# A change to a kernel

A Trainium2 kernel in raw Bass. Each change is traced through the code before it is run; then its result is given, and at the end why.

## The inputs

The reference program's inputs, by name, type and shape:

~~~text
x: float32 [1, 1024, 128]
ctx_1024: float32 [1, 6404, 128]
g_xattn: float32 [2]
g_ffn: float32 [2]
L0_xattn_Wq: float32 [128, 128]
L0_xattn_Wk: float32 [128, 128]
L0_xattn_Wv: float32 [128, 128]
L0_xattn_gru_wih: float32 [384, 128]
L0_xattn_gru_whh: float32 [384, 128]
L0_xattn_gru_bih: float32 [384]
L0_xattn_gru_bhh: float32 [384]
L0_xattn_slot_norm_w: float32 [128]
L0_xattn_input_norm_w: float32 [128]
L0_ffn_centroids: float32 [64, 128]
L0_ffn_expert_biases: float32 [64]
L0_ffn_Ws_up: float32 [128, 64]
L0_ffn_Ws_down: float32 [64, 128]
L0_ffn_W_up: float32 [64, 128, 64]
L0_ffn_W_down: float32 [64, 64, 128]
L1_xattn_Wq: float32 [128, 1024]
L1_xattn_Wkv: float32 [128, 2048]
L1_xattn_Wo: float32 [1024, 128]
L1_xattn_ln_g: float32 [128]
L1_xattn_ln_b: float32 [128]
L1_ffn_w_router: float32 [128, 8]
L1_ffn_w_gating: float32 [128, 8]
L1_ffn_w_gate: float32 [8, 128, 512]
L1_ffn_w_up: float32 [8, 128, 512]
L1_ffn_w_down: float32 [8, 512, 128]
~~~

## The kernel

This version passes the check below. Parts that the changes do not touch are left out, as marked.

~~~python
import math
import concourse.bass as bass
from concourse import mybir
from contextlib import ExitStack
FP32 = mybir.dt.float32
BF16 = mybir.dt.bfloat16
FP16 = mybir.dt.float16
ALU = mybir.AluOpType
ACT = mybir.ActivationFunctionType
AX = mybir.AxisListType
P = 128
D = 128
T = 1024
TT = T // P
M = 6404
GT = 4
G = -(-M // (P * GT))
MT = G * GT
MP = MT * P
FULL = M // P
TAIL = M - FULL * P
HEADS, DH = 16, 64
NITER = 3
SLOT_SCALE = D ** -0.5
HEAD_SCALE = DH ** -0.5
# ... lines 26 to 33 left out
CREDIT = 2
C_WIN, C_WSLOT, C_BIR, C_BIZ, C_BIN, C_BHR, C_BHZ, C_BHN, C_LNG, C_LNB = range(10)
def top(ap):
    return ap.bitcast(BF16).rearrange("p (n b) -> p b n", b=2)[:, 1, :]
def half(h):
    return slice(512 * h, 512 * h + 512)
def tile(i):
    return slice(P * i, P * i + P)
class Chain:
    def __init__(self, eng, sem, base=0):
        self.eng, self.sem, self.n = eng, sem, base
    def __call__(self, ins):
        self.n = self.n + 1
        ins.then_inc(self.sem, 1)
        self.eng.wait_ge(self.sem, self.n)
# ... lines 49 to 55 left out
def build(nc, x, ctx_rows, cols, gates, slot_w, cent_t, bias_e, wq1, wkv1, wo1, rout_w, ffn0_w, ffn1_w, out):
    with ExitStack() as stack:
# ... lines 58 to 66 left out
        k.ident_h = k.sb("ident_h", [P, P], FP16)
        k.mean_w = k.sb("mean_w", [P, P])
        k.zero_h = k.sb("zero_h", [P, 512], FP16)
# ... lines 70 to 79 left out
        k.e = k.sb("exps", [P, 2, T])
# ... lines 81 to 84 left out
        k.ps = stack.enter_context(nc.psum_tensor("ps", [P, 8, 512], FP32))
        with ExitStack() as l0:
# ... lines 87 to 91 left out
            with ExitStack() as at:
                slot_attention(k, at, slot_w)
# ... lines 94 to 114 left out
def prologue(k, scope, x, ctx_rows, cols, gates, cent_t, bias_e, rout_w):
    nc, ps = k.nc, k.ps
# ... lines 117 to 124 left out
    rn = k.sb("ctx_rn", [P, 2, GT, D], FP32, scope)
    ln = k.sb("ctx_ln", [P, 2, GT, D], FP32, scope)
# ... lines 127 to 135 left out
    def groups(eng, body):
        with eng.Fori(0, G // 2) as i:
            body(i * 2, 0)
            body(i * 2 + 1, 1)
        body(G - 1, 0)
    with nc.Block() as block:
        @block.sync
        def _(sp):
            body = ctx_rows[0, 0:FULL * P, :].rearrange("(j p) d -> p j d", p=P)
            last = ctx_rows[0, M - P:M, :]
# ... lines 146 to 148 left out
            for j in range(FULL, MT):
                sp.dma_start(rows[:, j, :], last).then_inc(ld_ctx[-1], 16)
# ... lines 151 to 155 left out
        def _(pool):
# ... lines 157 to 160 left out
            pool.tensor_copy(k.ident_h[:, :], k.ident[:, :]).then_inc(ready, 1)
# ... lines 162 to 166 left out
        def _(dve):
            chain = Chain(dve, d_ch)
            dve.memset(k.mean_w[:, :], 1.0 / D)
            dve.memset(k.zero_h[:, :], 0.0)
            dve.memset(k.eps5[:, :], 1e-5)
            chain(dve.memset(k.eps6[:, :], 1e-6))
            for c in range(MT // CH):
                dve.wait_ge(ld_ctx[c], 16 * (1 + (c == MT // CH - 1) * (MT - FULL)))
                with dve.Fori(CH * c, CH * c + CH) as j:
# ... lines 176 to 194 left out
            def rows_of(g, b):
                dve.wait_ge(pt_ready, g + 1)
                for u in range(GT):
                    j = g * GT + u
                    ins = dve.tensor_scalar(rn[:, b, u, :], rows[:, j, :], rms[:, bass.ds(j, 1)], None, ALU.mult)
                ins.then_inc(pn_ready, 1)
                dve.wait_ge(lt_ps, g + 1)
                for u in range(GT):
                    j = g * GT + u
                    ins = dve.tensor_scalar(ln[:, b, u, :], rows[:, j, :], lnr[:, bass.ds(j, 1)], lnm[:, bass.ds(j, 1)],
                                            ALU.mult, ALU.add)
                ins.then_inc(ln_ready, 1)
            def lows(g, b):
                dve.wait_ge(pth_done, g + 1)
                dve.tensor_tensor(k.ptl[:, bass.ds(g * 512, 512)], ps[:, b, :], k.pth[:, bass.ds(g * 512, 512)],
                                  ALU.subtract).then_inc(ptl_done, 1)
                dve.wait_ge(ch_done, g + 1)
                dve.tensor_tensor(k.cl[:, bass.ds(g * 512, 512)], lt[:, b, :], k.ch[:, bass.ds(g * 512, 512)],
                                  ALU.subtract).then_inc(cl_done, 1)
            rows_of(0, 0)
            with dve.Fori(0, G // 2) as i:
# ... lines 216 to 218 left out
            lows(G - 1, 0)
        @block.tensor
        def _(pe):
            pe.sem_inc(lt_ps, CREDIT)
            pe.sem_inc(pt_ready, CREDIT)
            pe.wait_ge(ready, 1)
            def turn(g, b):
                pe.wait_ge(pn_ready, g + 1)
                pe.wait_ge(ptl_done, g + 1)
                for u in range(GT):
# ... lines 229 to 232 left out
                for u in range(GT):
# ... lines 234 to 237 left out
        def _(act):
            act.sem_inc(lt_done, CREDIT)
            act.sem_inc(ptl_done, CREDIT)
            act.sem_inc(cl_done, CREDIT)
# ... lines 242 to 246 left out
            def split(g, b):
                for u in range(GT):
                    j = g * GT + u
                    act.activation(k.pn[:, j, 0:D], rows[:, j, :], ACT.Copy, scale=rms[:, bass.ds(j, 1)])
                act.wait_ge(pt_ready, g + 1 + CREDIT)
                act.activation(k.pth[:, bass.ds(g * 512, 512)], ps[:, b, :], ACT.Copy).then_inc(pth_done, 1)
                act.wait_ge(lt_ps, g + 1 + CREDIT)
                act.wait_ge(cl_done, g + 1)
                act.activation(lt[:, b, :], ps[:, 2 + b, :], ACT.Identity, bias=k.cols[:, C_LNB:C_LNB + 1],
                               scale=k.cols[:, C_LNG:C_LNG + 1]).then_inc(lt_done, 1)
                act.wait_ge(lt_done, g + 1 + CREDIT)
                act.activation(k.ch[:, bass.ds(g * 512, 512)], lt[:, b, :], ACT.Copy).then_inc(ch_done, 1)
# ... lines 259 to 264 left out
def norm_rows(k, scope, tag):
    nc, ps = k.nc, k.ps
# ... lines 267 to 270 left out
    with nc.Block() as block:
        @block.vector
        def _(dve):
# ... lines 274 to 286 left out
            for h in range(2):
                dve.wait_ge(hi_ready, h + 1)
                dve.tensor_tensor(k.xtl[:, half(h)], ps[:, h, :], k.xth[:, half(h)], ALU.subtract)
        @block.scalar
        def _(act):
            act.wait_ge(aggr_done, TT)
            act.activation(sd[:, 0, :], k.mv[:, :, 1], ACT.Sqrt, bias=k.eps5[:, :]).then_inc(sd_ready, 1)
            for h in range(2):
                act.wait_ge(turned, h + 1)
                act.activation(k.xt[:, half(h)], ps[:, h, :], ACT.Copy)
                act.activation(k.xth[:, half(h)], ps[:, h, :], ACT.Copy).then_inc(hi_ready, 1)
# ... lines 298 to 305 left out
    nc, ps = k.nc, k.ps
# ... lines 307 to 321 left out
def slot_attention(k, scope, slot_w):
    nc, ps = k.nc, k.ps
# ... lines 324 to 330 left out
    R = 4
# ... lines 332 to 335 left out
    nb = k.sb("slot_nb", [P, R, 1], FP32, scope)
# ... lines 337 to 343 left out
    s_ready, nb_ready, exp_done, el_ready, v_ready, pv_done, m_dve = (
# ... lines 345 to 347 left out
    acc = [ps[:, 4 + i // 3, (D + 1) * (i % 3):(D + 1) * (i % 3) + D + 1] for i in range(TT)]
    with nc.Block() as block:
# ... lines 350 to 354 left out
        def _(act):
            act.sem_inc(exp_done, CREDIT)
        @block.tensor
        def _(pe):
            pe.sem_inc(pv_done, R)
    with nc.Fori(0, NITER) as it:
        with nc.Block() as block:
            @block.scalar
            def _(act):
# ... lines 364 to 368 left out
                act.activation(t[2][:, :], t[1][:, :], ACT.Exp, scale=-0.5).then_inc(rs_ready, 1)
                for h in range(2):
                    act.wait_ge(q_ps, it * 2 + h + 1)
                    act.activation(t[1][:, half(h)], ps[:, 2 + h, :], ACT.Copy).then_inc(q_sb, 1)
                for h in range(2):
                    act.wait_ge(qf_ready, it * 2 + h + 1)
                    act.activation(qh[:, half(h)], t[0][:, half(h)], ACT.Copy).then_inc(qh_ready, 1)
            @block.vector
            def _(dve):
# ... lines 378 to 380 left out
                for h in range(2):
                    dve.wait_ge(qk_ps, it * 2 + h + 1)
                    dve.tensor_scalar(t[0][:, half(h)], ps[:, 4 + h, :], k.win_s[:, :], None,
                                      ALU.mult).then_inc(qf_ready, 1)
                for h in range(2):
                    dve.wait_ge(qh_ready, it * 2 + h + 1)
                    dve.tensor_tensor(ql[:, half(h)], t[0][:, half(h)], qh[:, half(h)], ALU.subtract)
            @block.tensor
            def _(pe):
                pe.wait_ge(sq_ready, it + 1)
                for h in range(2):
                    ins = pe.matmul(ps[:, h, :], k.mean_w[:, :], t[0][:, half(h)], start=True, stop=True)
                ins.then_inc(ss_ready, 1)
                pe.wait_ge(sn_ready, it + 1)
                for h in range(2):
                    pe.matmul(ps[:, 2 + h, :], wq, t[3][:, half(h)], start=True, stop=True).then_inc(q_ps, 1)
                for h in range(2):
                    pe.wait_ge(q_sb, it * 2 + h + 1)
                    pe.matmul(ps[:, 4 + h, :], wk, t[1][:, half(h)], start=True, stop=True).then_inc(qk_ps, 1)
        with nc.Block() as block:
            n0 = it * MT
            @block.tensor
            def _(pe):
                def scores(j, b):
                    pe.wait_ge(exp_done, n0 + j + 1)
                    cols_j = bass.ds(j * P, P)
                    for h in range(2):
                        pe.matmul(ps[:, 2 * b + h, :], k.pth[:, cols_j], qh[:, half(h)], start=True, stop=False)
                        pe.matmul(ps[:, 2 * b + h, :], k.pth[:, cols_j], ql[:, half(h)], start=False, stop=False)
                        ins = pe.matmul(ps[:, 2 * b + h, :], k.ptl[:, cols_j], qh[:, half(h)], start=False, stop=True)
                    ins.then_inc(s_ready, 1)
                def values(j, q):
                    pe.wait_ge(v_ready, n0 + j + 1)
                    pe.wait_ge(el_ready, n0 + j + 1)
                    for i in range(TT):
                        eh = top(e[:, q, tile(i)])
                        pe.matmul(acc[i], eh, vh[:, q, :], start=False, stop=False, skip_group_check=True)
                        pe.matmul(acc[i], eh, vl[:, q, :], start=False, stop=False, skip_group_check=True)
                        ins = pe.matmul(acc[i], el[:, q, tile(i)], vh[:, q, :], start=False, stop=False,
                                        skip_group_check=True)
                    ins.then_inc(pv_done, 1)
                for n in range(3):
                    pe.matmul(ps[:, 4 + n, :], k.zero_h[:, 0:P], k.zero_h[:, :], start=True, stop=False,
                              skip_group_check=True)
                for j in range(R - 1):
                    scores(j, j % 2)
                with pe.Fori(0, MT // R - 1) as i:
                    for q in range(R):
                        values(i * R + q, q)
                        scores(i * R + q + R - 1, (q + 1) % 2)
                for j in range(MT - R, MT):
                    values(j, j % R)
                    if j + R - 1 < MT:
                        scores(j + R - 1, (j + 1) % 2)
            @block.scalar
            def _(act):
                act.preload_act_table(ACT.Exp)
                with act.Fori(0, MT // R) as i:
                    for q in range(R):
# ... lines 440 to 442 left out
                        act.activation(e[:, q, :].rearrange("p (h n) -> p h n", h=2), ps[:, 2 * b:2 * b + 2, :],
                                       ACT.Exp, bias=nb[:, q, :], accum_out=sums[:, q, :]).then_inc(exp_done, 1)
            @block.gpsimd
            def _(pool):
                with pool.Fori(0, MT // R) as i:
                    for q in range(R):
                        pool.wait_ge(exp_done, n0 + i * R + q + 1 + CREDIT)
# ... lines 450 to 452 left out
            def _(dve):
                STEPS = 4
                def shift(j, q, n):
                    dve.wait_ge(s_ready, n0 + j + 1)
                    dve.tensor_reduce(mx[:, q, :], ps[:, 2 * (q % 2):2 * (q % 2) + 2, :], AX.XY, ALU.max).then_inc(m_dve, 1)
                    dve.wait_ge(m_dve, n + 1)
                    dve.tensor_scalar(nb[:, q, :], mx[:, q, :], -1.0, LIFT, ALU.mult, ALU.add).then_inc(nb_ready, 1)
                def scaled(j, q, n):
                    dve.wait_ge(exp_done, n0 + j + 1 + CREDIT)
# ... lines 462 to 472 left out
                with dve.Fori(0, MT // R - 1) as i:
# ... lines 474 to 483 left out
        with nc.Block() as block:
            r, z, hn_r, n_t, u_t = t[0], t[1], t[2], t[3], t[4]
            @block.vector
            def _(dve):
# ... lines 488 to 494 left out
                for i in range(TT):
                    dve.tensor_scalar(t[3][:, tile(i)], acc[i][:, 0:D], den[:, 1, i:i + 1], None,
# ... lines 497 to 509 left out
            def _(pe):
# ... lines 511 to 515 left out
                for h in range(2):
                    pe.wait_ge(ut_sb, it * 2 + h + 1)
                    pe.matmul(ps[:, 2 + h, :], wv, u_t[:, half(h)], start=True, stop=True).then_inc(up_ps, 1)
                pe.wait_ge(up_sb, it * 2 + 2)
                for h in range(2):
                    pe.matmul(ps[:, 4 + h, :], wih[2], t[2][:, half(h)], start=True, stop=True)
                    pe.matmul(ps[:, 6 + h, :], whh[2], slots[:, half(h)], start=True, stop=True)
                    for n in range(2):
                        pe.matmul(ps[:, 2 * n + h, :], wih[n], t[2][:, half(h)], start=True, stop=False)
                        ins = pe.matmul(ps[:, 2 * n + h, :], whh[n], slots[:, half(h)], start=False, stop=True)
                    ins.then_inc(gate_ps, 1)
            @block.scalar
            def _(act):
                for h in range(2):
                    act.wait_ge(ut_ps, it * 2 + h + 1)
                    act.activation(u_t[:, half(h)], ps[:, h, :], ACT.Copy,
                                   scale=k.cols[:, C_WIN:C_WIN + 1]).then_inc(ut_sb, 1)
                for h in range(2):
                    act.wait_ge(up_ps, it * 2 + h + 1)
                    act.activation(t[2][:, half(h)], ps[:, 2 + h, :], ACT.Copy).then_inc(up_sb, 1)
# ... lines 536 to 543 left out
def widen(k, scope, tag, cwt, weigh):
    nc, ps = k.nc, k.ps
    turned, hi_ready = k.sem(f"{tag}_turned"), k.sem(f"{tag}_hi")
    with nc.Block() as block:
# ... lines 548 to 553 left out
        def _(act):
            act.wait_ge(turned, 1)
            act.activation(cwt[:, 0, :].rearrange("p (h n) -> p h n", h=2), ps[:, 0:2, :], ACT.Copy).then_inc(hi_ready, 1)
# ... lines 557 to 561 left out
def top_experts(k, scope, cwt):
    nc, ps = k.nc, k.ps
# ... lines 564 to 571 left out
    with nc.Block() as block:
# ... lines 573 to 578 left out
        def _(act):
            act.wait_ge(d_ch, 1)
            act.activation(sig[:, :, :], aff, ACT.Exp, scale=-1.0).then_inc(e_ready, 1)
# ... lines 582 to 587 left out
        def _(dve):
# ... lines 589 to 602 left out
            chain(dve.tensor_reduce(total[:, 0, :], sig[:, :, :], AX.X, ALU.add))
# ... lines 604 to 609 left out
def soft_experts(k, scope, cwt):
    nc, ps = k.nc, k.ps
# ... lines 612 to 620 left out
    with nc.Block() as block:
# ... lines 622 to 628 left out
        def _(act):
            act.wait_ge(x_ready, 1)
            act.activation(prob[:, :, 0, :], logit[:, :, 0, :], ACT.Exp)
            act.activation(prob[:, :, 1, :], logit[:, :, 1, :], ACT.Exp, scale=10.0).then_inc(e_ready, 1)
# ... lines 633 to 636 left out
        def _(dve):
            chain = Chain(dve, d_ch)
            dve.wait_ge(lg_ready, 1)
            chain(dve.tensor_reduce(mx[:, :, :], lg, AX.X, ALU.max))
# ... lines 641 to 643 left out
            chain(dve.tensor_reduce(total[:, 0, :, :], prob[:, :, :, :], AX.X, ALU.add))
# ... lines 645 to 648 left out
            chain(dve.tensor_reduce(cs[:, 0, :], cw[:, :, :], AX.X, ALU.add))
# ... lines 650 to 655 left out
def experts(k, scope, tag, cwt, w_dram, gate):
    nc, ps = k.nc, k.ps
# ... lines 658 to 678 left out
    assert nch % STEP == 0
    with nc.Block() as block:
# ... lines 681 to 692 left out
        def _(pe):
            pe.sem_inc(down_done, CREDIT)
        @block.vector
        def _(dve):
            dve.sem_inc(a_ready, CREDIT)
    with nc.Block() as block:
        def bodies(eng, body):
            with eng.Fori(0, BODIES) as i:
# ... lines 701 to 703 left out
        def _(sp):
# ... lines 705 to 708 left out
            with sp.Fori(1, nch // RAW) as i:
                for r in range(RAW):
                    sp.wait_ge(wl_ready, (i - 1) * RAW + r + 1)
                    sp.dma_start(raw[:, r, :], w_dram[bass.ds(i * RAW + r, 1)].rearrange("c p n -> (c p) n")).then_inc(ld[r], 16)
# ... lines 713 to 718 left out
        def split_loop(eng, weights, halves):
# ... lines 720 to 722 left out
            with eng.Fori(0, n) as i:
# ... lines 724 to 739 left out
                    pool.wait_ge(down_done, n + 1)
                    pool.tensor_tensor(al[:, h, :], a[:, h, :], ah[:, h, :], ALU.subtract).then_inc(al_ready, 1)
            split_loop(pool, low, halves)
        @block.scalar
        def _(act):
            def high(c, r, loaded):
                act.wait_ge(ld[r], loaded)
                if not isinstance(c, int) or c >= AHEAD:
                    act.wait_ge(down_done, c * 2 - 2 * AHEAD)
                act.activation(wh[:, r, :], raw[:, r, :], ACT.Copy).then_inc(wh_ready, 1)
            def halves(c):
                for h in range(2):
                    n = c * 2 + h
                    act.wait_ge(up_ready, n + 1)
                    act.wait_ge(a_ready, n + 1)
                    act.activation(inner[:, h, :], ps[:, h, :], ACT.Silu).then_inc(in_ready, 1)
                for h in range(2):
                    n = c * 2 + h
                    act.wait_ge(a_ready, n + 1 + CREDIT)
                    act.wait_ge(down_done, n + 1)
                    act.activation(ah[:, h, :], a[:, h, :], ACT.Copy).then_inc(ah_ready, 1)
            act.preload_act_table(ACT.Silu)
            split_loop(act, high, halves)
            act.wait_ge(down_done, 2 * nch + CREDIT)
            act.activation(y[:, :].rearrange("p (h n) -> p h n", h=2), ps[:, 6:8, :], ACT.Copy)
        @block.vector
        def _(dve):
            def weigh(c, s):
                for h in range(2):
                    n = c * 2 + h
                    dve.wait_ge(in_ready, n + 1)
                    if gated:
                        dve.tensor_tensor(inner[:, h, :], inner[:, h, :], ps[:, 2 + h, :], ALU.mult).then_inc(m_ready, 1)
                        dve.wait_ge(m_ready, n + 1)
                    dve.wait_ge(down_done, n + 1)
                    dve.tensor_tensor(a[:, h, :], inner[:, h, :], ps[:, SPREAD + h, :], ALU.mult).then_inc(a_ready, 1)
            bodies(dve, weigh)
        @block.tensor
        def _(pe):
            def product(bank, w, h, first, last):
                b = w[0]
                pe.matmul(ps[:, bank, :], wh[:, b, w[1]], k.xth[:, half(h)], start=True, stop=False)
                pe.matmul(ps[:, bank, :], wh[:, b, w[1]], k.xtl[:, half(h)], start=False, stop=False)
                return pe.matmul(ps[:, bank, :], wl[:, b, w[1]], k.xth[:, half(h)], start=False, stop=True)
            def up(c, b, pick_at):
                pe.wait_ge(wl_ready, c + 1)
                for h in range(2):
                    pe.wait_ge(a_ready, c * 2 + h + 1)
                    for m in range(nw - 1):
                        product(2 * m + h, (b, slice(m * P, m * P + P)), h, True, True)
                    pe.matmul(ps[:, SPREAD + h, :], pick[:, pick_at, :], cwt[:, 0, half(h)], start=True, stop=False)
                    pe.matmul(ps[:, SPREAD + h, :], pick[:, pick_at, :], cwt[:, 1, half(h)], start=False,
                              stop=True).then_inc(up_ready, 1)
            def down(c, b):
                for h in range(2):
                    pe.wait_ge(al_ready, c * 2 + h + 1)
                    pe.matmul(ps[:, 6 + h, :], wh[:, b, down_w], ah[:, h, :], start=False, stop=False, skip_group_check=True)
                    pe.matmul(ps[:, 6 + h, :], wl[:, b, down_w], ah[:, h, :], start=False, stop=False, skip_group_check=True)
                    pe.matmul(ps[:, 6 + h, :], wh[:, b, down_w], al[:, h, :], start=False, stop=False,
                              skip_group_check=True).then_inc(down_done, 1)
            for h in range(2):
                pe.matmul(ps[:, 6 + h, :], k.zero_h[:, 0:P], k.zero_h[:, :], start=True, stop=False,
                          skip_group_check=True)
            def at(c):
                return c // CPE if gated else c
            up(0, 0, at(0))
            if gated:
                with pe.Fori(0, E1 - 1) as i:
                    for s in range(CPE):
                        up(i * CPE + s + 1, (s + 1) % RAW, i + (s + 1) // CPE)
                        down(i * CPE + s, s % RAW)
                for c in range(nch - CPE, nch - 1):
                    up(c + 1, (c + 1) % RAW, at(c + 1))
                    down(c, c % RAW)
            else:
                with pe.Fori(0, (nch - 1) // RAW) as i:
                    for s in range(RAW):
                        up(i * RAW + s + 1, (s + 1) % RAW, i * RAW + s + 1)
                        down(i * RAW + s, s % RAW)
            down(nch - 1, (nch - 1) % RAW)
# ... lines 820 to 827 stand in the diff
    LEAD = R - 1
    DVE_UNITS = [3, 7]
    POOL_UNITS = [u for u in range(GU) if u not in DVE_UNITS]
    ND = len(DVE_UNITS)
    LOW_LEAD = 2
    e = k.e[:, :, :].rearrange("p a (b n) -> p (a b) n", b=2)
    el = k.el[:, :, :].rearrange("p a (b n) -> p (a b) n", b=2)
    ka, kb = (k.sb(n, [P, 2, MP], FP16, scope) for n in ("keys_a", "keys_b"))
    v = k.sb("values", [P, 2, MT, 2 * DH + 1], FP16, scope)
    qa, qb = (k.sb(n, [P, 2, T], FP16, scope) for n in ("q_a", "q_b"))
    wqh, wql, wkh, wkl = (k.sb(n, [P, HEADS * P], FP16, scope) for n in ("wq_h", "wq_l", "wk_h", "wk_l"))
    wvh, wvl = (k.sb(n, [P, HEADS * DH], FP16, scope) for n in ("wv_h", "wv_l"))
    runmax = k.sb("run_max", [P, TT, G], FP32, scope)
    cmax = k.sb("c_max", [P, TT], FP32, scope)
# ... lines 842 to 848 stand in the diff
        with nc.Block() as block:
            @block.sync
            def _(sp):
                sp.dma_start(w[:, 0:HEADS * DH], wq1).then_inc(ld_w, 16)
                sp.dma_start(w[:, HEADS * DH:3 * HEADS * DH], wkv1).then_inc(ld_w, 16)
            @block.scalar
            def _(act):
                act.wait_ge(ld_w, 32)
                for n, hi in ((0, wqh), (1, wkh)):
                    src = w[:, n * HEADS * DH:(n + 1) * HEADS * DH].rearrange("p (h d) -> p h d", d=DH)
                    for s in range(2):
                        act.activation(hi[:, :].rearrange("p (h s d) -> p h s d", s=2, d=DH)[:, :, s, :], src,
                                       ACT.Copy).then_inc(h_ready, 1)
                act.activation(wvh[:, :], w[:, 2 * HEADS * DH:3 * HEADS * DH], ACT.Copy).then_inc(h_ready, 1)
            @block.vector
            def _(dve):
                dve.wait_ge(h_ready, 5)
                for n, hi, lo in ((0, wqh, wql), (1, wkh, wkl)):
                    src = w[:, n * HEADS * DH:(n + 1) * HEADS * DH].rearrange("p (h d) -> p h d", d=DH)
                    for s in range(2):
                        at = [x[:, :].rearrange("p (h s d) -> p h s d", s=2, d=DH)[:, :, s, :] for x in (lo, hi)]
                        dve.tensor_tensor(at[0], src, at[1], ALU.subtract)
                dve.tensor_tensor(wvl[:, :], w[:, 2 * HEADS * DH:3 * HEADS * DH], wvh[:, :], ALU.subtract)
                for b in range(2):
                    dve.tensor_copy(v[:, b, :, DH], k.mask[:, :])
                dve.wait_ge(w_ch, 2)
                for b in range(2):
                    dve.memset(kb[DH:DH + 1, b, :], 1.0)
            @block.gpsimd
            def _(pool):
                for b in range(2):
                    pool.memset(qb[DH:P, b, :], 0.0)
                    pool.memset(kb[DH:P, b, :], 0.0).then_inc(w_ch, 1)
                pool.wait_ge(w_ch, 2)
                pool.memset(cz[:, :, :], 0.0)
    side_ready, side_free, qc_ready, kh_ready, kb_ready, vh_ready, c_ready, cu_ready, c_dve = (
        k.sem(f"ap_{n}") for n in ("side_ready", "side_free", "qc", "kh", "kb", "vh", "c", "cu", "cdve"))
    s_ready, exp_done, pool_low, dve_low, pv_done, o_free, o_dve = (
        k.sem(f"am_{n}") for n in ("s", "exp", "pool_low", "dve_low", "pv", "o_free", "odve"))
    with nc.Block() as block:
        @block.scalar
        def _(act):
            act.sem_inc(exp_done, R)
        @block.tensor
        def _(pe):
# ... lines 894 to 909 stand in the diff
            with eng.Fori(0, HEADS // 2 - 1) as hp:
                run(hp * 2, 0, hp * 2 + 1, 1)
                run(hp * 2 + 1, 1, hp * 2 + 2, 0)
            run(HEADS - 2, 0, HEADS - 1, 1)
            run(HEADS - 1, 1, None, 0)
        Q_USE, K_USE, V_USE = 0, 2, 3
        V_STEP, K_STEP = 2, 5
        USE_OF = {0: 0, 1: 1, 2: 3, 3: 4, 4: 5, 5: 7, 6: 8, 7: 9}
        GV_USE, GK_USE = 2, 6
        def maxima_of(u, last):
            if not last:
# ... lines 921 to 927 stand in the diff
                pe.wait_ge(side_free, n * USES + use + 1)
# ... lines 929 to 954 stand in the diff
                    pe.wait_ge(dve_low, h * (G * ND) + g * ND + DVE_UNITS.index(u) + 1)
                else:
                    pe.wait_ge(pool_low, h * (G * (GU - ND)) + g * (GU - ND) + POOL_UNITS.index(u) + 1)
                j = g * GT + u // 2
                for i in range(GT):
                    o = acc[:, u % 2, i, :]
                    eh = top(e[:, u % R, tile(i)])
                    pe.matmul(o, eh, v[:, hb, j, 0:DH + 1], start=False, stop=False, skip_group_check=True)
                    pe.matmul(o[:, 0:DH], eh, v[:, hb, j, DH + 1:2 * DH + 1], start=False, stop=False, skip_group_check=True)
                    ins = pe.matmul(o, el[:, u % R, tile(i)], v[:, hb, j, 0:DH + 1], start=False, stop=False,
                                    skip_group_check=True)
                ins.then_inc(pv_done, 1)
            def start(h, hb, n, nb):
                if n is not None:
                    at = bass.ds(n * P, P)
                    for c in range(2):
                        o = ps[:, bank(c), :]
# ... lines 972 to 1053 stand in the diff
                        pool.tensor_tensor(el[:, u % R, :], e[:, u % R, :], top(e[:, u % R, :]),
                                           ALU.subtract).then_inc(pool_low, 1)
# ... lines 1056 to 1071 stand in the diff
                    for c in range(2):
                        dve.wait_ge(qc_ready, n * 2 + c + 1)
# ... lines 1074 to 1082 stand in the diff
                        dve.wait_ge(exp_done, h * UNITS + g * GU + w + 1 + R)
# ... lines 1084 to 1099 stand in the diff
                        rows = slice(MT - GT, MT)
# ... lines 1101 to 1108 stand in the diff
                    dve.reciprocal(rec[:, :, :], acc[:, :, :, DH]).then_inc(o_dve, 1)
                    dve.wait_ge(o_dve, h + 1)
                    for a in range(2):
                        ins = dve.tensor_tensor(att[:, a, :, bass.ds(h * DH, DH)], acc[:, a, :, 0:DH],
                                                rec[:, a, :].unsqueeze(2).to_broadcast([P, GT, DH]), ALU.mult)
                    ins.then_inc(o_free, 1)
            walk(dve, start, group, stop)
    output_projection(k, att, wo1)
def output_projection(k, att, wo1):
    nc, ps = k.nc, k.ps
    NCK = HEADS * DH // P
    wo = k.ch[:, 0:NCK * P * 2].bitcast(FP32).rearrange("p (c d) -> p c d", c=NCK)
    at = k.e
    ld, turned, copied, y_ready = (k.sem(f"wo_{n}") for n in ("ld", "turned", "copied", "y"))
    with nc.Block() as block:
        @block.sync
        def _(sp):
            sp.dma_start(wo, wo1.rearrange("(c p) d -> p c d", p=P)).then_inc(ld, 16)
        @block.tensor
        def _(pe):
            for n in range(2):
                pe.matmul(ps[:, 4 + n, :], k.zero_h[:, 0:P], k.zero_h[:, :], start=True, stop=False, skip_group_check=True)
            def turn(c):
                if c >= 2:
                    pe.wait_ge(copied, c - 1)
                for i in range(TT):
                    ins = pe.transpose(ps[:, 2 * (c % 2) + i // GT, tile(i % GT)], att[:, i // GT, i % GT, tile(c)], k.ident[:, :])
                ins.then_inc(turned, 1)
            turn(0)
            pe.wait_ge(ld, 16)
            for c in range(NCK):
                if c + 1 < NCK:
                    turn(c + 1)
                pe.wait_ge(copied, c + 1)
                for i in range(TT):
                    ins = pe.matmul(ps[:, 4 + i // GT, tile(i % GT)], at[:, c % 2, tile(i)], wo[:, c, :],
                                    start=False, stop=False, skip_group_check=True)
            ins.then_inc(y_ready, 1)
        @block.scalar
        def _(act):
            for c in range(NCK):
                act.wait_ge(turned, c + 1)
                b = c % 2
                act.activation(at[:, b, :].rearrange("p (h n) -> p h n", h=2), ps[:, 2 * b:2 * b + 2, :],
                               ACT.Copy).then_inc(copied, 1)
        @block.vector
        def _(dve):
            dve.wait_ge(y_ready, 1)
            rows = k.x[:, :, :].rearrange("p (a i) d -> p a (i d)", a=2)
            dve.scalar_tensor_tensor(out=rows, in0=ps[:, 4:6, :], scalar=k.tg[:, 2:3], in1=rows, op0=ALU.mult, op1=ALU.add)
def kernel(**inputs):
    import numpy as np
    import concourse.bacc as bacc
    from concourse import mybir as my
    from concourse.bass_utils import run_bass_kernel_spmd as run
    a = {n: np.asarray(v) for n, v in inputs.items()}
    f = np.float32
    x = np.ascontiguousarray(a["x"])
    bih, bhh = (a[f"L0_xattn_gru_{n}"].reshape(3, 128) for n in ("bih", "bhh"))
    arrays = {
        "x": x,
        "ctx": np.ascontiguousarray(a["ctx_1024"]),
        "cols": np.ascontiguousarray(np.stack(
            [a["L0_xattn_input_norm_w"], a["L0_xattn_slot_norm_w"], *bih, *bhh, a["L1_xattn_ln_g"], a["L1_xattn_ln_b"]], 1)),
        "gates": np.ascontiguousarray(np.broadcast_to(
            np.stack([a["g_xattn"], a["g_ffn"]], 1).reshape(1, 4), (128, 4))),
        "slot_w": np.ascontiguousarray(np.concatenate(
            [a["L0_xattn_Wq"].T, a["L0_xattn_Wk"], a["L0_xattn_Wv"].T, a["L0_xattn_gru_wih"].T, a["L0_xattn_gru_whh"].T], 1)),
        "cent_t": np.ascontiguousarray(a["L0_ffn_centroids"].T),
        "bias_e": np.ascontiguousarray(np.broadcast_to(a["L0_ffn_expert_biases"][None], (128, 64))),
        "wq1": np.ascontiguousarray(a["L1_xattn_Wq"]),
        "wkv1": np.ascontiguousarray(a["L1_xattn_Wkv"]),
        "wo1": np.ascontiguousarray(a["L1_xattn_Wo"]),
        "rout_w": np.ascontiguousarray(np.concatenate([a["L1_ffn_w_router"], a["L1_ffn_w_gating"]], 1)),
    }
    up = a["L0_ffn_W_up"].reshape(32, 2, 128, 64).transpose(0, 2, 1, 3).reshape(32, 128, 128)
    dn = a["L0_ffn_W_down"].reshape(32, 128, 128)
    w0 = np.zeros((33, 128, 256), f)
    w0[:32, :, :128], w0[:32, :, 128:] = up, dn
    w0[32, :, :64], w0[32, :64, 128:] = a["L0_ffn_Ws_up"], a["L0_ffn_Ws_down"]
# ... lines 1189 to 1199 left out
~~~

## The check

Each version is built for the chip and then run in the instruction-level simulator with its race detector on. The run must end, and the outputs must be finite and agree with the reference within bounds. A version can fail by a data race, a semaphore race, a deadlock, NaN or inf, wrong values, a read of memory that it has not written, or a refusal by the build. The simulator fills memory that was never written with NaN and refuses most reads of bytes that still belong to an earlier tile.

## Change 1, to the kernel above

~~~diff
--- before.py
+++ after.py
@@ -820,8 +820,12 @@
     residual(k, f"{tag}_res", y, gate)
 def cross_attention(k, scope, wq1, wkv1, wo1):
     nc, ps = k.nc, k.ps
+    NB = 3
+    O_BANK, SIDE_BANK = NB, NB + 2
     START, GUSES = 4, TT + 2
-    USES = START + G * TT + (G - 1) * 2 + 2
+    C_USE = START + G * TT + (G - 1) * 2
+    USES = -(-(C_USE + 2) // NB) * NB
+    assert (G - 1) % NB == 0
     GU = 2 * GT
     UNITS = G * GU
     R = 4
@@ -842,7 +846,7 @@
     cz = k.sb("c_spread", [P, TT, P], FP16, scope)
     rec = k.sb("o_rec", [P, 2, GT], FP32, scope)
     att = k.sb("att_rows", [P, 2, GT, HEADS * DH], FP32, scope)
-    acc = ps[:, 4:6, 0:GT * (DH + 1)].rearrange("p a (i d) -> p a i d", d=DH + 1)
+    acc = ps[:, O_BANK:O_BANK + 2, 0:GT * (DH + 1)].rearrange("p a (i d) -> p a i d", d=DH + 1)
     ld_w, h_ready, w_ch = k.sem("a1_ldw"), k.sem("a1_wh"), k.sem("a1_wch")
     with ExitStack() as ws:
         w = att[:, :, :, :].rearrange("p a i d -> p (a i d)")[:, 0:3 * HEADS * DH]
@@ -894,16 +898,17 @@
             pe.sem_inc(pv_done, R)
         @block.vector
         def _(dve):
-            dve.sem_inc(side_free, CREDIT)
+            dve.sem_inc(side_free, NB)
             dve.sem_inc(o_free, 1)
     with nc.Block() as block:
         def walk(eng, start, group, stop):
             def run(h, hb, n, nb):
                 if start:
                     start(h, hb, n, nb)
-                with eng.Fori(0, G - 1) as g:
-                    group(h, hb, n, nb, g, False)
-                group(h, hb, n, nb, G - 1, True)
+                with eng.Fori(0, (G - 1) // NB) as gs:
+                    for gi in range(NB):
+                        group(h, hb, n, nb, gs * NB + gi, gi, False)
+                group(h, hb, n, nb, G - 1, 0, True)
                 if stop:
                     stop(h, hb, n, nb)
             run(None, 1, 0, 0)
@@ -921,7 +926,11 @@
                 return [(u, USE_OF[u])]
             return [(i, i) for i in (2 * u, 2 * u + 1) if i < TT]
         def bank(use):
-            return 6 + use % 2
+            return SIDE_BANK + use % NB
+        def group_bank(gi, use):
+            return bank(START + gi * GUSES + use)
+        def score_bank(gi, u):
+            return (gi * GU + u) % NB
         @block.tensor
         def _(pe):
             def side(n, use, products):
@@ -929,26 +938,26 @@
                 for o, l, r, first, last in products:
                     ins = pe.matmul(o, l, r, start=first, stop=last)
                 ins.then_inc(side_ready, 1)
-            def keys(n, g, use, parity):
+            def keys(n, g, use, at_bank):
                 at, cols_g = bass.ds(n * P, P), bass.ds(g * 512, 512)
-                o = ps[:, bank(parity), :]
+                o = ps[:, at_bank, :]
                 side(n, use, [(o, wkh[:, at], k.ch[:, cols_g], True, False),
                               (o, wkh[:, at], k.cl[:, cols_g], False, False),
                               (o, wkl[:, at], k.ch[:, cols_g], False, True)])
-            def vals(n, g, use, parity):
+            def vals(n, g, use, at_bank):
                 prods = []
                 for u in range(GT):
-                    o = ps[:, bank(parity), DH * u:DH * u + DH]
+                    o = ps[:, at_bank, DH * u:DH * u + DH]
                     rows, at = bass.ds(g * 512 + u * P, P), bass.ds(n * DH, DH)
                     prods += [(o, k.ch[:, rows], wvh[:, at], True, False),
                               (o, k.ch[:, rows], wvl[:, at], False, False),
                               (o, k.cl[:, rows], wvh[:, at], False, True)]
                 side(n, use, prods)
-            def scores(h, hb, g, u):
-                pe.wait_ge(exp_done, h * UNITS + g * GU + u + 1)
+            def scores(h, hb, g, u, b):
+                pe.wait_ge(exp_done, h * UNITS + g * GU + u + 1 + R - NB)
                 at = bass.ds(g * 512 + u // 2 * P, P)
-                pe.matmul(ps[:, u % R, :], ka[:, hb, at], qa[:, hb, half(u % 2)], start=True, stop=False)
-                pe.matmul(ps[:, u % R, :], kb[:, hb, at], qb[:, hb, half(u % 2)], start=False,
+                pe.matmul(ps[:, b, :], ka[:, hb, at], qa[:, hb, half(u % 2)], start=True, stop=False)
+                pe.matmul(ps[:, b, :], kb[:, hb, at], qb[:, hb, half(u % 2)], start=False,
                           stop=True).then_inc(s_ready, 1)
             def values(h, hb, g, u):
                 if u in DVE_UNITS:
@@ -972,82 +981,85 @@
                         side(n, Q_USE + c, [(o, wqh[:, at], k.xth[:, half(c)], True, False),
                                             (o, wqh[:, at], k.xtl[:, half(c)], False, False),
                                             (o, wql[:, at], k.xth[:, half(c)], False, True)])
-                    keys(n, 0, K_USE, K_USE)
-                    vals(n, 0, V_USE, V_USE)
+                    keys(n, 0, K_USE, bank(K_USE))
+                    vals(n, 0, V_USE, bank(V_USE))
                 if h is not None:
                     pe.wait_ge(o_free, h + 1)
                     for c in range(2):
-                        pe.matmul(ps[:, 4 + c, :], k.zero_h[:, 0:P], k.zero_h[:, :], start=True, stop=False,
+                        pe.matmul(ps[:, O_BANK + c, :], k.zero_h[:, 0:P], k.zero_h[:, :], start=True, stop=False,
                                   skip_group_check=True)
-            def group(h, hb, n, nb, g, last):
+            def group(h, hb, n, nb, g, gi, last):
                 for u in range(GU):
                     if h is not None and not (last and u + LEAD >= GU):
-                        scores(h, hb, g, u + LEAD)
+                        scores(h, hb, g, u + LEAD, score_bank(gi, u + LEAD))
                     if n is not None and not last and u == V_STEP:
-                        vals(n, g + 1, START + g * GUSES + GV_USE, GV_USE)
+                        vals(n, g + 1, START + g * GUSES + GV_USE, group_bank(gi, GV_USE))
                     if n is not None and not last and u == K_STEP:
-                        keys(n, g + 1, START + g * GUSES + GK_USE, GK_USE)
+                        keys(n, g + 1, START + g * GUSES + GK_USE, group_bank(gi, GK_USE))
                     if h is not None:
                         values(h, hb, g, u)
                     if n is not None:
                         for i, use in maxima_of(u, last):
-                            side(n, START + g * GUSES + use, [(ps[:, bank(use), :], qa[:, nb, tile(i)],
+                            side(n, START + g * GUSES + use, [(ps[:, group_bank(gi, use), :], qa[:, nb, tile(i)],
                                                                ka[:, nb, bass.ds(g * 512, 512)], True, True)])
                     if n is not None and last:
                         if u == GU - LEAD - 1:
                             pe.wait_ge(c_ready, n + 1)
                             for c in range(2):
-                                side(n, USES - 2 + c, [(ps[:, bank(c), tile(i)], cz[:, 4 * c + i, :],
-                                                        k.ident_h[:, :], True, True) for i in range(4)])
+                                side(n, C_USE + c, [(ps[:, bank(C_USE + c), tile(i)], cz[:, 4 * c + i, :],
+                                                     k.ident_h[:, :], True, True) for i in range(4)])
+                            pe.sem_inc(side_ready, USES - C_USE - 2)
                         if u == GU - LEAD:
-                            pe.wait_ge(side_free, n * USES + USES + CREDIT)
+                            pe.wait_ge(side_free, n * USES + USES + NB)
                             pe.wait_ge(cu_ready, n + 1)
                             pe.wait_ge(kb_ready, n * G + G)
+                            if h is not None:
+                                pe.wait_ge(exp_done, h * UNITS + UNITS + R)
                         if u >= GU - LEAD:
-                            scores(n, nb, 0, u + LEAD - GU)
+                            scores(n, nb, 0, u + LEAD - GU, score_bank(0, u + LEAD - GU))
             walk(pe, start, group, None)
         @block.scalar
         def _(act):
-            def keys(n, nb, g, use, parity):
+            def keys(n, nb, g, use, at_bank):
                 cols_g = bass.ds(g * 512, 512)
                 act.wait_ge(side_ready, n * USES + use + 1)
-                act.activation(ka[:, nb, cols_g], ps[:, bank(parity), :], ACT.Copy).then_inc(kh_ready, 1)
+                act.activation(ka[:, nb, cols_g], ps[:, at_bank, :], ACT.Copy).then_inc(kh_ready, 1)
                 act.wait_ge(kh_ready, n * G + g + 1)
                 act.activation(kb[0:DH, nb, cols_g], ka[0:DH, nb, cols_g], ACT.Copy).then_inc(kb_ready, 1)
-            def vals(n, nb, g, use, parity):
+            def vals(n, nb, g, use, at_bank):
                 act.wait_ge(side_ready, n * USES + use + 1)
                 act.activation(v[:, nb, bass.ds(g * GT, GT), 0:DH],
-                               ps[:, bank(parity), 0:GT * DH].rearrange("p (u d) -> p u d", d=DH),
+                               ps[:, at_bank, 0:GT * DH].rearrange("p (u d) -> p u d", d=DH),
                                ACT.Copy).then_inc(vh_ready, 1)
-            def exps(h, g, u):
+            def exps(h, g, u, b):
                 act.wait_ge(s_ready, h * UNITS + g * GU + u + 1)
                 act.wait_ge(pv_done, h * UNITS + g * GU + u + 1)
-                act.activation(e[:, u % R, :], ps[:, u % R, :], ACT.Exp).then_inc(exp_done, 1)
+                act.activation(e[:, u % R, :], ps[:, b, :], ACT.Exp).then_inc(exp_done, 1)
             def start(h, hb, n, nb):
                 if n is not None:
                     for c in range(2):
                         act.wait_ge(side_ready, n * USES + Q_USE + c + 1)
                         act.activation(qa[:, nb, half(c)], ps[:, bank(c), :], ACT.Copy, scale=HEAD_SCALE).then_inc(qc_ready, 1)
-                    keys(n, nb, 0, K_USE, K_USE)
-                    vals(n, nb, 0, V_USE, V_USE)
-            def group(h, hb, n, nb, g, last):
+                    keys(n, nb, 0, K_USE, bank(K_USE))
+                    vals(n, nb, 0, V_USE, bank(V_USE))
+            def group(h, hb, n, nb, g, gi, last):
                 for u in range(GU):
                     if h is not None and not (last and u + LEAD >= GU):
-                        exps(h, g, u + LEAD)
+                        exps(h, g, u + LEAD, score_bank(gi, u + LEAD))
                     if n is not None and not last and u == V_STEP:
-                        vals(n, nb, g + 1, START + g * GUSES + GV_USE, GV_USE)
+                        vals(n, nb, g + 1, START + g * GUSES + GV_USE, group_bank(gi, GV_USE))
                     if n is not None and not last and u == K_STEP:
-                        keys(n, nb, g + 1, START + g * GUSES + GK_USE, GK_USE)
+                        keys(n, nb, g + 1, START + g * GUSES + GK_USE, group_bank(gi, GK_USE))
                     if n is not None and last and u == GU - LEAD - 1:
-                        act.wait_ge(side_ready, n * USES + USES)
-                        act.activation(qb[DH:DH + 1, nb, half(1)], ps[DH:DH + 1, bank(1), :], ACT.Copy).then_inc(cu_ready, 1)
+                        act.wait_ge(side_ready, n * USES + C_USE + 2)
+                        act.activation(qb[DH:DH + 1, nb, half(1)], ps[DH:DH + 1, bank(C_USE + 1), :], ACT.Copy).then_inc(cu_ready, 1)
                     if n is not None and last and u >= GU - LEAD:
-                        exps(n, 0, u + LEAD - GU)
+                        exps(n, 0, u + LEAD - GU, score_bank(0, u + LEAD - GU))
             act.preload_act_table(ACT.Exp)
             walk(act, start, group, None)
         @block.gpsimd
         def _(pool):
-            def group(h, hb, n, nb, g, last):
+            def group(h, hb, n, nb, g, gi, last):
                 if h is not None:
                     for u in POOL_UNITS:
                         pool.wait_ge(exp_done, h * UNITS + g * GU + u + 1 + R)
@@ -1056,16 +1068,16 @@
             walk(pool, None, group, None)
         @block.vector
         def _(dve):
-            def low_values(n, nb, g, parity):
+            def low_values(n, nb, g, at_bank):
                 rows = bass.ds(g * GT, GT)
                 dve.wait_ge(vh_ready, n * G + g + 1)
                 dve.tensor_tensor(v[:, nb, rows, DH + 1:2 * DH + 1],
-                                  ps[:, bank(parity), 0:GT * DH].rearrange("p (u d) -> p u d", d=DH),
+                                  ps[:, at_bank, 0:GT * DH].rearrange("p (u d) -> p u d", d=DH),
                                   v[:, nb, rows, 0:DH], ALU.subtract).then_inc(side_free, 1)
-            def low_keys(n, nb, g, parity):
+            def low_keys(n, nb, g, at_bank):
                 cols_g = bass.ds(g * 512, 512)
                 dve.wait_ge(kh_ready, n * G + g + 1)
-                dve.tensor_tensor(ka[DH:P, nb, cols_g], ps[DH:P, bank(parity), :], ka[DH:P, nb, cols_g],
+                dve.tensor_tensor(ka[DH:P, nb, cols_g], ps[DH:P, at_bank, :], ka[DH:P, nb, cols_g],
                                   ALU.subtract).then_inc(side_free, 1)
             def start(h, hb, n, nb):
                 if n is not None:
@@ -1074,9 +1086,9 @@
                         dve.scalar_tensor_tensor(out=qb[0:DH, nb, half(c)], in0=ps[0:DH, bank(c), :], scalar=HEAD_SCALE,
                                                  in1=qa[0:DH, nb, half(c)], op0=ALU.mult,
                                                  op1=ALU.subtract).then_inc(side_free, 1)
-                    low_keys(n, nb, 0, K_USE)
-                    low_values(n, nb, 0, V_USE)
-            def group(h, hb, n, nb, g, last):
+                    low_keys(n, nb, 0, bank(K_USE))
+                    low_values(n, nb, 0, bank(V_USE))
+            def group(h, hb, n, nb, g, gi, last):
                 for u in range(GU):
                     if h is not None and (u + LOW_LEAD) % GU in DVE_UNITS and u + LOW_LEAD < GU:
                         w = u + LOW_LEAD
@@ -1084,16 +1096,16 @@
                         dve.tensor_tensor(el[:, w % R, :], e[:, w % R, :], top(e[:, w % R, :]),
                                           ALU.subtract).then_inc(dve_low, 1)
                     if n is not None and not last and u == V_STEP:
-                        low_values(n, nb, g + 1, GV_USE)
+                        low_values(n, nb, g + 1, group_bank(gi, GV_USE))
                     if n is not None and not last and u == K_STEP:
-                        low_keys(n, nb, g + 1, GK_USE)
+                        low_keys(n, nb, g + 1, group_bank(gi, GK_USE))
                     if n is not None:
                         for i, use in maxima_of(u, last):
                             dve.wait_ge(side_ready, n * USES + START + g * GUSES + use + 1)
-                            dve.tensor_reduce(runmax[:, i, bass.ds(g, 1)], ps[:, bank(use), :], AX.X,
+                            dve.tensor_reduce(runmax[:, i, bass.ds(g, 1)], ps[:, group_bank(gi, use), :], AX.X,
                                               ALU.max).then_inc(side_free, 1)
                     if n is not None and last and u == TT // 2 - 1:
-                        dve.wait_ge(side_free, n * USES + USES - 2 + CREDIT)
+                        dve.wait_ge(side_free, n * USES + C_USE + NB)
                         dve.tensor_reduce(cmax[:, :], runmax[:, :, :], AX.X, ALU.max).then_inc(c_dve, 1)
                         dve.wait_ge(c_dve, n + 1)
                         dve.tensor_scalar(cz[:, :, DH], cmax[:, :], -1.0, LIFT, ALU.mult, ALU.add).then_inc(c_ready, 1)
@@ -1101,8 +1113,9 @@
                         dve.tensor_tensor(v[:, nb, rows, :], v[:, nb, rows, :],
                                           k.mask[:, rows].unsqueeze(2).to_broadcast([P, GT, 2 * DH + 1]), ALU.mult)
                     if n is not None and last and u == GU - LEAD:
-                        dve.wait_ge(side_ready, n * USES + USES - 1)
-                        dve.tensor_copy(qb[DH:DH + 1, nb, half(0)], ps[DH:DH + 1, bank(0), :]).then_inc(side_free, 2)
+                        dve.wait_ge(side_ready, n * USES + C_USE + 1)
+                        dve.tensor_copy(qb[DH:DH + 1, nb, half(0)],
+                                        ps[DH:DH + 1, bank(C_USE), :]).then_inc(side_free, USES - C_USE)
             def stop(h, hb, n, nb):
                 if h is not None:
                     dve.wait_ge(pv_done, h * UNITS + UNITS + R)
~~~

### Trace

1. Hunks in order.
- Constants: `NB = 3`, `O_BANK = 3`, `SIDE_BANK = 5`. `G = 13`, so `C_USE = 4 + 104 + 24 = 132` and `USES = 135` (previously 134).
- `acc`: moves from PSUM banks 4-5 to 3-4.
- Credits and `walk`: `side_free` starts at 3. Groups run as `Fori(0, 4)` times three unrolled bodies, plus the last group with `gi = 0`.
- Bank functions: side banks 5-7 and score banks 0-2.
- PE: bank arguments, the `exp_done` threshold, the zeroing of `acc`, the C uses, a new `pe.sem_inc(side_ready, USES - C_USE - 2)`, and a new `exp_done` wait.
- ACT: bank arguments, and the wait for the second C use.
- GpSimd: signature only.
- DVE: bank arguments, the `side_free` and `side_ready` thresholds, and an increment of `USES - C_USE`.

2. Bank budget. Scores take 0-2, `acc` takes 3-4 and side products take 5-7, so eight banks with no overlap. `acc` uses 4*65 = 260 fp32 of 512 in each bank. `O_BANK + c` zeroes exactly 3 and 4. The later output projection lies in its own Block.

3. Does `score_bank(gi, u)` name the same bank on PE and ACT, and does it rotate? The global unit is `g*8 + u` with `g = 3*gs + gi`, and 24*gs is 0 modulo 3, so the formula equals unit % 3. At `gi = 2, u + LEAD = 10` it gives 26 % 3 = 2, and unit 2 of the next trip's `gi = 0` is also bank 2. The last group has g = 12, and 96 % 3 = 0, so `gi = 0` fits. Both engines call it with equal arguments.

4. Is a score bank reused too early? `pe.wait_ge(exp_done, h * UNITS + g * GU + u + 1 + R - NB)` with initial credit 4 means that unit k needs k + 2 - 4 = k - 2 exps, that is units 0 to k-3. That is the previous user of bank k % 3. Unit 0 needs 2, and units 1 and 2 need 3 and 4; the credit meets all three.

5. The head boundary breaks the rotation: 104 % 3 = 2. Unit 102 was on bank 0, and the next head's unit 0 goes to bank 0 as well. The ordinary wait covers only exps through 101. `pe.wait_ge(exp_done, h * UNITS + UNITS + R)` demands all 104 before the first of these scores.
Can that wait hang? PE has issued scores through u = 7 by step u = 4, and ACT issues exp u = 7 at its own step 4. That exp needs `pv_done` ≥ h*104 + 104, with credit 4 the values through unit 99, and PE has already issued values through unit 100. No cycle.

6. Side banks. `group_bank(gi, use)` uses 4 + 10*gi + use. The true use adds 30*gs, which is 0 modulo 3, and the last group adds 120, also 0. `USES = 135` is divisible by 3, so the formula stays aligned over the heads.

7. Side reuse. `pe.wait_ge(side_free, n * USES + use + 1)` with credit 3 requires uses through use-3 to be freed. V at use 3 reuses bank 5 after Q at use 0. DVE frees in use order: Q 0, 1, K 2, V 3. In a group the order is maxima 0, 1, then V 2, 3, 4, 5, then K 6, 7, 8, 9. The ACT readers of K and V finish before DVE's free, through `kh_ready` and `vh_ready`. The last group's maxima are uses 124-131, and the C uses 132 and 133 go to banks 5 and 6.

8. `side_free` over one head: 132 frees precede `dve.wait_ge(side_free, n * USES + C_USE + NB)`, that is 135 for n = 0. Then `.then_inc(side_free, USES - C_USE)` adds 3, reaching 138. PE's `n * USES + USES + NB` is 138. The count closes, and `cu_ready` covers ACT's reading of bank 6.

9. `side_ready` over one head: 132 matmul increments, two more for the C uses, then the padding increment of 1. The total is 135, so the totals also match.

10. Are the three final increments ordered? PE's tail at u = 4 is:
`side(n, C_USE + c, ...)` for c = 0 and 1, each with four matmuls and an increment attached to the last, followed directly by `pe.sem_inc(side_ready, USES - C_USE - 2)`.
No wait stands between the last matmul and `sem_inc`. `sem_inc` carries no matmul. The Trainium skill's PSUM page places semaphore operations among sequencer-only instructions: the sequencer waits for earlier instructions to be dispatched, not completed, so a trailing increment is no completion signal.

11. Numbers for n = 0. Before the C uses, `side_ready` is 132: DVE's maxima waits preceded `c_ready`, so those increments have arrived. PE dispatches eight matmuls into banks 5 and 6, and the padding increment can raise the semaphore to 133 while all are in flight.
DVE's `dve.wait_ge(side_ready, n * USES + C_USE + 1)` asks for 133 and means use 132. The padding alone can meet it, and then `tensor_copy` reads bank 5 under PE's write.
ACT's wait for `C_USE + 2` = 134 means use 133. Padding plus use 132 meets it, and ACT may then read bank 6 before use 133 lands.

12. Could another wait close it? Between the C matmuls and these reads DVE waits on `exp_done` at most, for an older unit, and with h None not even that. ACT has at most the waits of `exps` for an older unit and its `side_ready` wait before reading. PE's next waits come after the increment. `c_ready` precedes the matmuls. Nothing ties the padding to their completion. The other printed `sem_inc` credits stand in Blocks of their own, before the counting starts, so they do not mix with in-flight increments.

13. Remaining operands: ACT and DVE read PSUM as fp32, each matmul output lies within one bank, and no GpSimd operand moved. The nested loop depth is unchanged, with three bodies per trip. Register use cannot be counted from the printed lines.

14. Ranking. Bank rotation, credits and the head-boundary wait all hold. The fault is the padding increment: the waits for 133 and 134 can be met by it instead of the matmul increments they stand for. It first occurs at the end of the first walk run (h None, n = 0). The expected report is a semaphore race; the data race on banks 5 and 6 follows from it. The remaining doubt is whether the simulator orders `sem_inc` behind PE's earlier matmuls.

Verdict before the run: it fails with a semaphore race (chance of passing: 27 in 100).

### Result

The version failed with a data race.

~~~text
RaceCondition: Single-core race (core 0)
READ(keys_a) without proper synchronization with prior op WRITE(keys_a) which is Activation instruction #483, but this READ is only synchronized with Activation instructions through #482.
Prior Instruction I-8518 : ACT Activation wait:S[ap_side_ready]>=3 out=[dt.float16@keys_a_set:[[13312, 128], [1, 512]]] in=[dt.float32@ps_set+3584:[[4096, 128], [1, 512]], 0, 1, 0] func=ActivationFunctionType.Copy  update:S[ap_kh]++1
Current Instruction I-2932 :  PE Matmult out=[dt.float32@ps_set+3072:[[4096, 128], [1, 512]]] in=[dt.float16@keys_a_set:R[PE_tmp_2930][[13312, 128], [1, 512]], dt.float16@q_a_set:[[2048, 128], [1, 128]]] start_tensor_calc=True stop_tensor_calc=True tile_size=(128, 128) tile_position=(0, 0)  update:S[ap_side_ready]++1
~~~

## Trying a fix

The PE read is the first maxima product of a head: `ps_set+3072` is bank 6, use 4. The Activation write is `keys` at `K_USE`, waiting for `ap_side_ready` 3. Use 4 waits for `side_free` 5. With credit 2 that meant three frees, Q, Q and K. `dve.sem_inc(side_free, NB)` leaves only the two Q frees, proving the Activation instructions through #482, not #483. DVE's write of `ka[DH:P]` is uncovered too. PE must wait for K's free, which follows both writes; one wait in `start` keeps three banks. Later key groups remain covered: a group's first use requires frees three uses back, and K is four back. The padding slip of steps 10 to 12 is separate: its increment must follow both C readers.

~~~diff
--- before.py
+++ after.py
@@ -984,4 +984,5 @@
                     keys(n, 0, K_USE, bank(K_USE))
                     vals(n, 0, V_USE, bank(V_USE))
+                    pe.wait_ge(side_free, n * USES + K_USE + 1 + NB)
                 if h is not None:
                     pe.wait_ge(o_free, h + 1)
@@ -1009,8 +1010,8 @@
                                 side(n, C_USE + c, [(ps[:, bank(C_USE + c), tile(i)], cz[:, 4 * c + i, :],
                                                      k.ident_h[:, :], True, True) for i in range(4)])
-                            pe.sem_inc(side_ready, USES - C_USE - 2)
                         if u == GU - LEAD:
                             pe.wait_ge(side_free, n * USES + USES + NB)
                             pe.wait_ge(cu_ready, n + 1)
+                            pe.sem_inc(side_ready, USES - C_USE - 2)
                             pe.wait_ge(kb_ready, n * G + G)
                             if h is not None:
~~~

The new wait is for 6 at n = 0, three credits and three frees, so both writes of `ka` precede use 4. DVE can supply them without a later PE instruction. The padding now follows DVE's final `side_free` increment and ACT's `cu_ready`, hence both waits for the C products; the head total stays 135. Remaining risks are an extra PE register expression, another order that the smaller credit used to supply, and the simulator's treatment of a bare increment. Chance of passing: 82 in 100.

The patched version passed the check.

The run confirms both hunks together; the padding hunk was not tested alone, and the patched version was not run on a chip. The wait cures the fault, but holds PE before zeroing `acc` and its next scores, giving up that overlap; just before use 4 would do. "its increment must follow both C readers" is too strong: a larger increment on the last C matmul also serves.

## Why change 1 failed

A wait on a count orders only what that count implies. No PE wait on `kh_ready` guarded `ka` here: before the change the order came solely from the free in `low_keys`, which the credit of 2 made the first maxima product wait for. On the chip the same early read could occur: the Trainium skill's architecture page says engines run in parallel and synchronize only through semaphores. An actual wrong result is not run.

The trace in hindsight. Step 7 went wrong by omission. It took `side_free` with "credit 3 requires uses through use-3 to be freed" and tested only bank reuse, as if that wait protected nothing else. The maxima product also reads `qa` and `ka`. Putting use 4 into step 7's own formula gives frees through use 1, while `K_USE` is 2.

The padding increment of steps 10 to 12 is a separate suspicion, resting on the PSUM page's account of sequencer instructions. The message does not mention it, so its failure is not run. Step 14 wrongly ranked it first, although the first maxima run much earlier. Its claim that the credits hold is false as well. In step 12, "stand in Blocks of their own" is false for the prologue: `pe.sem_inc(lt_ps, CREDIT)` and `act.sem_inc(ptl_done, CREDIT)`, for example, stand in the Block that counts on them, at the head of their engines' streams. This slip has no part in the reported race. The patched version issues `pe.sem_inc(side_ready, USES - C_USE - 2)` behind the `side_free` and `cu_ready` waits, which follow both C reads, so it does not have that hazard.

To carry over. When a change raises the credit of a buffer-rotation semaphore, recount for every waiter which completions its wait still implies, including operand data that the old, tighter count happened to order.
